# A change to a kernel

A Trainium2 kernel in raw Bass. Each change is traced through the code before it is run; then its result is given, and at the end why.

## The inputs

The reference program's inputs, by name, type and shape:

~~~text
L0_attn_x: float32 [4, 512, 128]
L0_attn_W_dq: float32 [64, 128]
L0_attn_W_uq: float32 [128, 64]
L0_attn_W_dkv: float32 [64, 128]
L0_attn_W_uk: float32 [128, 64]
L0_attn_W_uv: float32 [128, 64]
L0_attn_W_o: float32 [128, 128]
L0_ffn_router_w: float32 [128, 8]
L0_ffn_w0_kernel: float32 [8, 128, 688]
L0_ffn_w1_kernel: float32 [8, 128, 688]
L0_ffn_wo_kernel: float32 [8, 688, 128]
L1_attn_Wq: float32 [128, 128]
L1_attn_Wk: float32 [128, 128]
L1_attn_Wv: float32 [128, 128]
L1_attn_Wo: float32 [128, 128]
L1_attn_bo: float32 [128]
L1_ffn_Wr1: float32 [128, 32]
L1_ffn_br1: float32 [32]
L1_ffn_Wr2: float32 [32, 8]
L1_ffn_br2: float32 [8]
L1_ffn_Ws1: float32 [128, 512]
L1_ffn_bs1: float32 [512]
L1_ffn_Ws2: float32 [512, 128]
L1_ffn_bs2: float32 [128]
L1_ffn_We1: float32 [8, 128, 512]
L1_ffn_be1: float32 [8, 512]
L1_ffn_We2: float32 [8, 512, 128]
L1_ffn_be2: float32 [8, 128]
~~~

## The kernel

This version passes the check below. Parts that the changes do not touch are left out, as marked.

~~~python
from contextlib import ExitStack
import concourse.bass as bass
from concourse import mybir
F32 = mybir.dt.float32
F32R = mybir.dt.float32r
F16 = mybir.dt.float16
U32 = mybir.dt.uint32
I32 = mybir.dt.int32
BF16 = mybir.dt.bfloat16
ALU = mybir.AluOpType
ACT = mybir.ActivationFunctionType
AX = mybir.AxisListType.X
P = 128
BATCH, SEQ, C = 4, 512, 128
TOK = BATCH * SEQ
TILES = TOK // P
QT = SEQ // P
BLOCKS = TOK // 512
EPS = 1e-5
G, E = 8, 8
GTOK = TOK // G
CAP = (int(2.0 * GTOK / E) + 3) // 4 * 4
HID0 = 688
HCH = -(-HID0 // P)
HP = 8 * -(-HID0 // (8 * HCH))
HSZ = [min(HP, HID0 - HP * c) for c in range(HCH)]
SLOTS = E * CAP
# ... lines 28 to 31 left out
TURN = [2, 4]
RING0 = 4
EP = SLOTS // P
HID1 = 512
ICH = HID1 // P
E1 = E + 1
RH = C // 4
RING = 8
POOL_HEADS = 4
TOP = 2
STATIC = E
SLOTS1 = 256
# ... lines 44 to 49 stand in the diff
FIRST_SPARE = BLOCKS + TILE_ORDER.index(STATIC)
def spare_of(w):
    v = TILE_ORDER[w - BLOCKS] if w >= BLOCKS else 0
# ... lines 53 to 55 left out
def width(w):
    return 512 if w < BLOCKS else SLOTS1
PAIRS1 = TOP * TILES
# ... lines 59 to 65 stand in the diff
QUADS = NH // 4
UNITS = BATCH * QUADS
SCALE = float(HD) ** -0.5
# ... lines 69 to 79 left out
SPLIT_ORDER = [("up", e) for e in range(EARLY)] + [("router", 0), ("up", E)] + [("up", e) for e in range(EARLY, E)] + \
              [("down", E)] + [("down", e) for e in range(E)]
FIRST_DOWN = SPLIT_ORDER.index(("down", E))
# ... lines 83 to 89 stand in the diff
for _name, _n in CONST_PARTS:
    CONST_AT[_name] = (CONST_N, CONST_N + _n)
    CONST_N += _n
def constants():
    import numpy as np
    t = np.zeros((P, CONST_N), np.float32)
    def part(name):
        a, b = CONST_AT[name]
        return t[:, a:b]
    row = np.arange(P)[:, None]
    col = np.arange(P)[None, :]
    part("ident")[:] = row == col
    part("iota")[:] = 1 + np.arange(CAP)
    part("upper")[:] = row < col
# ... lines 104 to 110 stand in the diff
    part("e_id")[:] = np.arange(E)
    part("spare_id")[:] = np.arange(SPARE)
    part("rev")[:] = E - np.arange(E)
# ... lines 114 to 118 left out
class Chain:
    def __init__(self, eng, sem):
        self.eng, self.sem, self.n, self.i, self.per = eng, sem, 0, None, 0
    def step(self, ins):
        self.need(self.mark(ins))
    def mark(self, ins):
        ins.then_inc(self.sem, 1)
        self.n += 1
        return self.n
    def need(self, n):
        self.eng.wait_ge(self.sem, n if self.i is None else self.i * self.per + n)
# ... lines 130 to 135 left out
def program(nc, a, const, out):
    ctx = ExitStack()
    with ctx:
        where = {}
        def sb(name, shape, dt=F32):
            where[name] = -(-nc.sbuf_base // 32) * 32
            return ctx.enter_context(nc.sbuf_tensor(name, shape, dt))
        def over(name, under, skip, shape, dt):
            return nc.alloc_sbuf_tensor_at(name, shape, dt, offset=where[under] + skip)
        def sem(name):
            return ctx.enter_context(nc.semaphore(name))
        def sems(phase, names):
            return {n: sem(f"{phase}_{n}") for n in names.split()}
        K = sb("consts", [P, CONST_N])
        def const_part(name, rows=P):
            lo, hi = CONST_AT[name]
# ... lines 152 to 161 left out
        X = sb("X", [P, TILES, C])
        normed = sb("normed", [P, 2 * TOK])
        XN = normed[:, 0:TOK].rearrange("p (t c) -> p t c", t=TILES)
# ... lines 165 to 175 left out
        lg, ex, raw, eq, key, m1, rest, m2, place = [te("r_" + n) for n in
# ... lines 177 to 180 left out
        w1t, w2t, e2t, dent = [tt("t_" + n) for n in "w1 w2 e2 den".split()]
# ... lines 182 to 184 left out
        at = [(2 * HID0 + HCH * C) * n for n in range(2)]
        w_f = [warena[:, o:o + 2 * HID0].rearrange("p (k h) -> p k h", k=2) for o in at]
        wo_s = [warena[:, o + 2 * HID0:o + 2 * HID0 + HCH * C].rearrange("p (c m) -> p c m", c=HCH) for o in at]
        wide = sb("wide", [P, TILES, SLOTS])
        wide_r = over("wide_r", "wide", 0, [P, TILES, SLOTS], F32R)
        cmb = sb("cmb", [P, 4, SLOTS])
# ... lines 191 to 195 left out
        ei = sb("ei", [P, E, G, CAP])
        eo = sb("eo", [P, G, E, CAP])
# ... lines 198 to 218 left out
        h1 = eo_f[0:RH + 1, 0:TOK]
        wide_f = wide[:, :, :].rearrange("p t s -> p (t s)")
        def wide_part(k, n):
            return wide_f[:, 1024 * k:1024 * k + n]
        hid_h = over("hid_high", "wide", 0, [P, RING, 512], F32R)
        hid_f = over("hid_full", "wide", 4 * RING * 512, [P, RING, 512], F32)
# ... lines 225 to 239 stand in the diff
        spare_dl = [over(f"spare_dl{n}", u, o + 6144, [P, ICH, C], F32R) for n, (u, o) in enumerate(spare_at)]
# ... lines 241 to 255 stand in the diff
                              ("uqT", KVL, C), ("woT0", C, C), ("mqT", C, C), ("keffT", KVL, C), ("veff", KVL, C),
                              ("be1_rows", E1 * ICH, P), ("be2_rows", E1, C)):
            awk[n] = eo_f[0:rows, at:at + cols]
# ... lines 259 to 271 left out
        nm = sb("nm", [4, 2, SEQ], F32R)
# ... lines 273 to 279 left out
        o_T = over("o_T", "nm", 0, [P, 4 * P], F32)
        o_rows = ei_f[:, TOK:2 * TOK].rearrange("p (t c) -> p t c", t=TILES)
        kvT_t = eo_f[:, 0:4 * 2 * C].rearrange("p (s k d h) -> p s k d h", s=4, k=2, d=HD)
# ... lines 283 to 288 stand in the diff
        otmp = sb("otmp", [P, 16, HD])
        prepared = [(uqT, KVL, C), (woT0, C, C), (wq_rep[:, :, 0:3, :], C, C), (mqT, C, C), (keffT, KVL, C), (veff, KVL, C),
                    (wk_rep[:, :, 0:3, :], C, C), (wv[:, :], C, C)] + \
# ... lines 292 to 295 left out
        B = [pairs[n // 2][:, n % 2, :] for n in range(8)]
# ... lines 297 to 302 left out
        table = B[4][:, (2 * TILES + 1) * E:(2 * TILES + 1) * E + TABLE]
        slot = experts_of(B[4], (2 * TILES + 1) * E + TABLE, TILES)
        gates_p, key_p = [experts_of(B[5], n * TILES * E, TILES) for n in range(2)]
# ... lines 306 to 327 stand in the diff
              sems("f1", F1), sems("at1", MX)]
        PH.append(dict(PH[3]))
        for half, s in enumerate(PH):
            s["half"] = half
# ... lines 332 to 345 stand in the diff
            return n + s["pass1"] * PER1[name]
        def projected(n):
            return 2 + n if isinstance(n, int) and n < 6 else 6
# ... lines 349 to 362 left out
        def nm_dmas(eng, s, units):
            for u, j in units:
                eng.wait_ge(s["nm"], u + 1)
# ... lines 366 to 369 left out
        def _(sp):
            sp.dma_start(IDENT, const[:, 0:P]).then_inc(ident_in, 16)
            xv = a["L0_attn_x"].rearrange("b (t p) c -> p (b t) c", p=P)
            for q in range(4):
                sp.dma_start(X[:, 4 * q:4 * q + 4, :], xv[:, 4 * q:4 * q + 4, :]).then_inc(x_in, 16)
            sp.dma_start(K[:, P:], const[:, P:]).then_inc(const_in, 16)
            sp.dma_start(rw[:, :], a["L0_ffn_router_w"]).then_inc(f0_in, 16)
# ... lines 377 to 399 left out
            def experts(s):
# ... lines 401 to 403 left out
                with sp.Fori(0, E // 2 - 1) as i:
                    for n in range(2):
                        sp.wait_ge(s["up"], HCH * (2 * i + n + 1))
                        load_up(n, 2 * i + n + 2)
                        sp.wait_ge(s["down"], 2 * i + n + 1)
# ... lines 409 to 414 left out
            def mixing(s):
                with sp.Fori(0, BATCH) as i:
# ... lines 417 to 420 left out
                          .then_inc(s["o_out"], 16)
                    sp.wait_ge(s["o_out"], 64 * i + 64)
                    rows = heads_d[bass.ds(i, 1), :, :, :].rearrange("b h s d -> (b h s d)")
# ... lines 424 to 433 stand in the diff
                    for dst, src in ((spare_uh, u1h), (spare_ul, u1l)):
                        sp.dma_start(dst[r][:, :].bitcast(F32), src[:, bass.ds(e, 1), :].rearrange("p e h -> p (e h)").bitcast(F32))\
                          .then_inc(s[f"sw{r}"], 16)
                    for dst, src in ((spare_dh, d1h), (spare_dl, d1l)):
# ... lines 438 to 467 stand in the diff
            sp.wait_ge(PH[2]["up"], HCH * E)
            for e in range(E):
                sp.dma_start(d1[:, e, :, :], a[f1 + "We2"][e].rearrange("(c p) o -> p c o", p=P)).then_inc(d1_in, 16)
# ... lines 471 to 474 left out
            for q in range(4):
                sp.wait_ge(PH[5]["x"], n1(PH[5], "x", q + 1))
                sp.dma_start(out.rearrange("b (t p) c -> p (b t) c", p=P)[:, 4 * q:4 * q + 4, :],
                             X[:, 4 * q:4 * q + 4, :]).then_inc(x_out, 16)
            sp.wait_ge(x_out, 64)
        @block.gpsimd
        def _(pool):
# ... lines 482 to 486 left out
            pool.memset(m_b[:, TILES, :], 0.0).then_inc(zeros_up, 1)
            def token_low(s):
                for q in range(BLOCKS):
                    pool.wait_ge(mx0["xh"], BLOCKS * s["pass"] + q + 1)
                    pool.wait_ge(ln["xt_ps"], BLOCKS * s["half"] + q + 1)
                    part = slice(4 * q, 4 * q + 4)
# ... lines 493 to 498 left out
            def low_parts(s):
# ... lines 500 to 515 left out
                def gate(t, half):
                    rows = wide_r[:, bass.ds(t, 2), :].bitcast(F32).rearrange("p t (e c) -> p t e c", e=E)
# ... lines 518 to 559 left out
                def step(u, j, first=False, last=False):
                    if not last:
                        products(u + 1, (j + 1) % 4)
                    if not first:
                        weigh(u - 1, (j + 3) % 4)
# ... lines 565 to 576 left out
            def bias_row(s):
                pool.memset(h1[RH:RH + 1, :], 1.0).then_inc(s["ones_row"], 1)
            def split_weights():
                for n in range(EARLY, SPLITS):
                    full, hi, lo = expert_weights(n)
                    pool.wait_ge(split_h, n + 1)
                    if n == EARLY + 6:
# ... lines 584 to 586 left out
                        pool.wait_ge(PH[3]["ones_row"], 1)
                    if n >= EARLY + 4:
                        pool.wait_ge(ln["xn"], TILES * PH[3]["half"] + (4 if n < EARLY + 6 else TILES))
                    pool.tensor_tensor(lo, full, hi.bitcast(F32), ALU.subtract).then_inc(split_l, 1)
                pool.wait_ge(split_l, SPLITS)
            def mixture1(s):
                for k in range(POOL_UNITS * ICH):
# ... lines 594 to 619 stand in the diff
            values(PH[1])
            token_low(PH[2])
            first_low(PH[2])
# ... lines 623 to 628 left out
        def _(act):
            roots = 0
            def norm_std(t0, t1):
                nonlocal roots
                roots += 1
                act.wait_ge(ln["var"], roots)
                act.activation(std[:, t0:t1], std[:, t0:t1], ACT.Sqrt).then_inc(ln["std"], 1)
            def norm_block(s, q):
                act.wait_ge(ln["xt_ps"], BLOCKS * s["half"] + q + 1)
                dst = XT if s["split"] is None else XTH
                act.activation(dst[:, 512 * q:512 * q + 512], B[q % 2], ACT.Copy).then_inc(ln["xt"], 1)
# ... lines 640 to 642 left out
            def rectify(s, q):
                act.wait_ge(s["h1_ps"], n1(s, "h1_ps", q + 1))
                act.activation(h1[0:RH, 512 * q:512 * q + 512], B[2 + q % 2][0:RH, :], ACT.Relu,
                               bias=br1c[:, 0:1]).then_inc(s["h1"], 1)
            def high_weights(first, last):
                for n in range(first, last):
                    full, hi, _ = expert_weights(n)
                    if n == FIRST_DOWN:
                        act.wait_ge(d1_in, 16 * E1)
                    act.activation(hi, full, ACT.Copy).then_inc(split_h, 1)
            def take(k):
                dst, rows, cols = prepared[k]
# ... lines 655 to 659 left out
            def mixture0(s, first):
# ... lines 661 to 682 left out
                act.sem_inc(s["eo"], 2)
# ... lines 684 to 687 left out
                def high(c, i, n, first, last):
                    if c < 2:
                        rows, cc = ((HP, slice(0, HCH - 1)), (HSZ[-1], slice(HCH - 1, HCH)))[c]
# ... lines 691 to 782 left out
            def attention(s):
                norm(s)
                def hi(n, k):
# ... lines 786 to 794 left out
                def step(u, j, base, do):
                    n = base
                    for x in range(8):
                        kt, rp = x // 2, x % 2
                        q0 = P * kt
                        act.wait_ge(s["st"], 8 * u + x + 1)
                        act.activation(pt[:, kt, 2 * rp:2 * rp + 2, q0:SEQ], pairs[1 + rp][:, :, q0:SEQ],
                                       ACT.Exp, scale=SCALE).then_inc(s["exp"], 1)
                        if x in (0, 4) and "a" in do:
                            hi(n, x // 4)
                            n += 1
                        if x == 1 and "o" in do:
                            act.wait_ge(s["pv"], u)
                            act.activation(osb, B[7], ACT.Copy).then_inc(s["os"], 1)
                        if x == 2 and "m" in do:
                            max_hi(n, u + 1, (j + 1) % 4)
                            n += 1
# ... lines 812 to 829 left out
            def mixing(s):
# ... lines 831 to 843 left out
                def turned(b):
# ... lines 845 to 881 left out
        def _(dve):
# ... lines 883 to 910 left out
            def low_block(s, q):
                dve.wait_ge(ln["xt"], BLOCKS * s["half"] + q + 1)
                cols = slice(512 * q, 512 * q + 512)
# ... lines 914 to 918 left out
                dve.tensor_tensor(lg[:, :, :], lps, bc(top[:, :]), ALU.subtract).then_inc(s["shifted"], 1)
# ... lines 920 to 933 left out
            def mixture0(s, first):
# ... lines 935 to 969 left out
                with dve.Fori(0, E // 2) as i:
                    for n in range(2):
                        for c in range(HCH):
# ... lines 973 to 979 left out
                            dve.tensor_tensor(hid0_l[0:m, ring, :], hid0_f[0:m, ring, :], hid0_h[0:m, ring, :].bitcast(F32),
                                              ALU.subtract).then_inc(mx0["rest"], 1)
                            if c in TURN:
                                at = 4 * i + 2 * n + TURN.index(c)
                                dve.wait_ge(s["ct_ps"], at + 1)
# ... lines 985 to 994 left out
            def add_half(s, q, ps):
                dve.wait_ge(s["out"], q + 1)
                xq = X[:, 4 * q:4 * q + 4, :].rearrange("p t c -> p (t c)")
                ins = dve.scalar_tensor_tensor(xq, ps, 0.5, xq, ALU.mult, ALU.add)
                ins.then_inc(s["x"], 1)
# ... lines 1000 to 1005 stand in the diff
                count = ranks[:, TILES, :]
                ch.step(dve.tensor_scalar(spares[:, :], count, float(SLOTS1), None, ALU.is_gt))
                for k in range(2, TOK // SLOTS1):
# ... lines 1009 to 1015 left out
                ch.step(dve.tensor_tensor(slot, ranks[:, 0:TILES, :], place[:, :, :], ALU.add))
                ch.step(dve.tensor_tensor(slot, slot, bce(E_SLOTS), ALU.add))
                for m, at in ((m1, m1_p), (m2, m2_p)):
# ... lines 1019 to 1043 stand in the diff
                i = SPARE_ID.unsqueeze(2).to_broadcast([P, SPARE, E])
                dve.tensor_tensor(spare_to[:, :], spare_from[:, :], spares[:, :], ALU.add)
                ch.step(dve.tensor_tensor(spare_m[:, :, :], i, row(spare_from[:, :]), ALU.is_ge))
# ... lines 1047 to 1056 left out
                dve.tensor_reduce(be2o[:, :], spare_m[:, :, :], AX, ALU.add).then_inc(s["spare"], 1)
            def mixture1(s):
# ... lines 1059 to 1065 left out
                dve.tensor_tensor(m_b[:, 0:TILES, :], m1[:, :, :], m2[:, :, :], ALU.add).then_inc(s["m"], 1)
                places1(s)
                def low(w, c):
                    k = ICH * w + c
                    ring = k % RING
                    dve.wait_ge(s["silu"], n1(s, "silu", k + 1))
                    if c == ICH - 1:
                        dve.wait_ge(s["hi"], n1(s, "hi", w - POOL_UNITS + 1))
                    n = width(w)
                    dve.tensor_tensor(hid_l[:, ring, 0:n], hid_f[:, ring, 0:n], hid_h[:, ring, 0:n].bitcast(F32),
                                      ALU.subtract).then_inc(s["rest"], 1)
                def high(w):
                    k = ICH * w + ICH - 1
                    dve.wait_ge(s["silu"], n1(s, "silu", k + 1))
                    n = width(w)
                    dve.tensor_copy(hid_h[:, k % RING, 0:n], hid_f[:, k % RING, 0:n]).then_inc(s["hi"], 1)
# ... lines 1082 to 1084 left out
                def expert_out(w):
                    dve.wait_ge(s["down"], n1(s, "down", w + 1))
                    if w - BLOCKS >= 2:
                        dve.wait_ge(s["turned"], n1(s, "turned", w - 1))
                    if w == FIRST_SPARE:
                        dve.wait_ge(s["spare"], n1(s, "spare", 1))
                    dve.tensor_scalar(y_s[:, w % 2, :], B[6 + w % 2][:, 0:SLOTS1], bias(w), None, ALU.add).then_inc(s["ys"], 1)
                def take(w):
                    dve.wait_ge(s["turned"], n1(s, "turned", w + 1))
                    if w < BLOCKS:
                        xq = X[:, 4 * w:4 * w + 4, :].rearrange("p t c -> p (t c)")
# ... lines 1096 to 1104 stand in the diff
                def lows(w, between):
                    for c in range(ICH):
                        if c == ICH - 1:
# ... lines 1108 to 1126 left out
                dve.wait_ge(s["tanh"], n1(s, "tanh", 1))
                dve.tensor_scalar(w1t[:, :], e2t[:, :], 0.25, 0.25, ALU.mult, ALU.add)
                ch.step(dve.tensor_scalar(w2t[:, :], e2t[:, :], -0.25, 0.25, ALU.mult, ALU.add))
# ... lines 1130 to 1147 stand in the diff
                        norm_stats(4 * q, 4 * q + 4)
                if more:
                    norm_apply(TILES - 4, TILES, parts)
            def attention(s):
                def split(n, u, j, k):
                    dve.wait_ge(s["a_full"], n + 1)
                    dve.wait_ge(s["a_hi"], 2 * u + k + 1)
                    dst, lo = ((qs, Q_LO), (ks, K_LO))[k]
                    dve.scalar_tensor_tensor(dst[j], qk_hi[:, k, :].bitcast(F32), lo, B[projected(n)], ALU.mult, ALU.add)\
                       .then_inc(s["a_free"], 1)
                def max_lo(n, u, j):
                    dve.wait_ge(s["nm_hi"], u + 1)
                    dve.scalar_tensor_tensor(nm[:, 1, :], B[6][0:4, :], -1.0, nm[:, 0, :].bitcast(F32),
                                             ALU.mult, ALU.subtract).then_inc(s["nm"], 1)
                    dve.wait_ge(s["nm"], u + 1)
                    dve.sem_inc(s["a_free"], 1)
                def maxima(u, j, g):
                    r, blocks = MAXIMA[g]
                    dve.wait_ge(s["mx_ps"], NMAX * u + g + 1)
                    at = 0
                    for qt in blocks:
                        n = P * (qt + 1)
                        part = B[g % 2][:, at:at + n]
# ... lines 1171 to 1182 left out
                def heads_add(n, u, b, j):
                    dve.wait_ge(s["a_free"], n + 1)
                    o4 = otmp[:, :, :].rearrange("p (t r) d -> p t (r d)", r=4)
                    cols = slice(4 * HD * j, 4 * HD * (j + 1))
                    xs = X[:, bass.ds(4 * b, 4), cols]
                    dve.tensor_tensor(xs, xs, o4, ALU.add).then_inc(s["heads"], 1)
                def step(u, b, j, base, do):
                    n = base
                    for x in range(8):
                        if "b" in do:
                            maxima(u + 2, (j + 2) % 4, MAX_FIRST[x])
                        if x == 7 and "o" in do:
                            heads_add(n - 1, u - 1, b if j else b - 1, (j + 3) % 4)
                        if x in (1, 5) and "a" in do:
                            split(n, u + 3, (j + 3) % 4, x // 4)
                            n += 1
                        if x == 3 and "m" in do:
                            max_lo(n, u + 1, (j + 1) % 4)
                            n += 1
                        if x == 6 and "o" in do:
                            heads_out(n, u - 1)
                            n += 1
                        if "b" in do and x in MAX_SECOND:
                            maxima(u + 2, (j + 2) % 4, MAX_SECOND[x])
# ... lines 1207 to 1242 left out
                def step(u, j, score=True, exps=True, out=True):
                    last, summed = (j + 3) % 4, ch.n
                    if score:
                        dve.wait_ge(s["qkv"], u + 1)
                        if not (isinstance(u, int) and u < 2):
                            dve.wait_ge(s["sc_ps"], u - 1)
                        dve.tensor_tensor(*head_products(B[2 + j % 2][:, 0:(NH - POOL_HEADS) * HD], j, 0, NH - POOL_HEADS), ALU.mult).then_inc(s["made"], 1)
                    if exps:
                        dve.wait_ge(s["sc_ps"], u)
                        scores = B[4 + (j + 1) % 2][:, 0:NH * NH].rearrange("p (q k) -> p q k", q=NH)
                        top_of = ch.mark(dve.tensor_reduce(hmax[:, last, :], scores, AX, ALU.max))
                    if out:
                        ch.need(summed)
                        inverse = ch.mark(dve.reciprocal(hrec[:, (j + 2) % 4, :], hsum[:, (j + 2) % 4, :]))
                    if exps:
                        ch.need(top_of)
                        m3 = hmax[:, last, :].unsqueeze(2).to_broadcast([P, NH, NH])
                        dve.tensor_tensor(sc_t[:, last, :, :], scores, m3, ALU.subtract).then_inc(s["sub"], 1)
                    if out:
                        outputs(u - 2, (j + 2) % 4)
                        ch.need(inverse)
                        divide(u - 2, (j + 2) % 4)
                    if exps:
                        dve.wait_ge(s["ex"], u)
                        ch.mark(dve.tensor_reduce(hsum[:, last, :], pr_t[:, last, :, :], AX, ALU.add))
# ... lines 1268 to 1308 left out
        def _(pe):
# ... lines 1310 to 1320 left out
            def give(k):
                need, lhsT, rhs = gives[k]
                _, rows, cols = prepared[k]
# ... lines 1324 to 1343 left out
            def router(s, q):
# ... lines 1345 to 1350 left out
                cols = slice(512 * q, 512 * q + 512)
                parts(B[2 + q % 2][0:RH, :], wr1_h[:, :], wr1_l[:, :], XTH[:, cols], XTL[:, cols]).then_inc(s["h1_ps"], 1)
            def logits(s, q):
# ... lines 1354 to 1366 left out
            def mixture0(s, first):
# ... lines 1368 to 1407 left out
                def down(i, n, c):
# ... lines 1409 to 1471 left out
            def mixture1(s):
# ... lines 1473 to 1486 left out
                def inputs(w, c):
                    if w < BLOCKS:
                        cols = slice(512 * w, 512 * w + 512)
# ... lines 1490 to 1494 left out
                def up(w, c):
# ... lines 1496 to 1510 left out
                def down(w, c):
                    k = ICH * w + c
                    ring = k % RING
                    if c == 0 and w >= 2:
                        if w - 2 < BLOCKS:
                            pe.wait_ge(s["sh"], n1(s, "sh", w - 1))
                        else:
                            pe.wait_ge(s["ys"], n1(s, "ys", w - 1 - BLOCKS))
                    if w < POOL_UNITS:
                        pe.wait_ge(s["rest_s"], n1(s, "rest_s", k + 1))
                    else:
                        pe.wait_ge(s["rest"], n1(s, "rest", k - ICH * POOL_UNITS + 1))
# ... lines 1523 to 1531 left out
                    if c == ICH - 1:
                        ins.then_inc(s["down"], 1)
                def turn(w):
                    if w < BLOCKS:
                        pe.wait_ge(s["sh"], n1(s, "sh", w + 1))
                        src = shared_t[:, w, :]
                    else:
                        pe.wait_ge(s["ys"], n1(s, "ys", w - BLOCKS + 1))
                        src = y_s[:, w % 2, :]
                    if w > 0:
                        pe.wait_ge(s["taken"], n1(s, "taken", w))
                    for k in range(width(w) // P):
                        ins = pe.transpose(B[5][:, P * k:P * k + P], src[:, P * k:P * k + P], IDENT)
                    ins.then_inc(s["turned"], 1)
# ... lines 1546 to 1552 stand in the diff
                        pe.wait_ge(s["xl"], n1(s, "xl", v))
                    for k in range(ROWS1):
                        ins = pe.transpose(x_turned[:, P * k:P * k + P], x_t[:, r, k, :], IDENT)
                    ins.then_inc(s["xt"], 1)
# ... lines 1557 to 1559 left out
                def rank():
# ... lines 1561 to 1566 left out
                    ins.then_inc(s["ranked"], 1)
# ... lines 1568 to 1577 left out
                for n in range(PAIRS1):
                    if n % OH_CHUNK == 0:
                        pe.wait_ge(s["oh"], n1(s, "oh", n // OH_CHUNK + 1))
                    ins = pe.matmul(table, oh_b[:, n, :], oh_a[:, n, :], start=(n == 0), stop=(n == PAIRS1 - 1),
                                    skip_group_check=True)
                ins.then_inc(s["table"], 1)
# ... lines 1584 to 1605 left out
            def attention(s):
# ... lines 1607 to 1626 left out
                def rows_scores(j, g):
# ... lines 1628 to 1630 left out
                    at = 0
# ... lines 1632 to 1637 left out
                def rows(u, j, g):
# ... lines 1639 to 1667 left out
                def step(u, b, j, base, do):
                    n = base
                    pe.wait_ge(s["a_free"], base)
                    pe.wait_ge(s["nm_dma"], 32 * (u + 1))
                    for x in range(8):
                        scores(u, j, x, (u + 2, (j + 2) % 4, MAX_FIRST[x]) if "b" in do else None)
                        if x == 0 and "a" in do:
                            project(n, b + 1 if j else b, (j + 3) % 4, 0)
                            n += 1
                        if x == 2 and "m" in do:
                            max_rows(n, u + 1, (j + 1) % 4)
                            n += 1
                        if x == 4 and "a" in do:
                            project(n, b + 1 if j else b, (j + 3) % 4, 1)
                            n += 1
                        if x == 6 and "o" in do:
                            heads_turn(n, u - 1)
                            n += 1
                        if "b" in do and x in MAX_SECOND:
                            rows(u + 2, (j + 2) % 4, MAX_SECOND[x])
                        if x < 2 and "o" in do:
                            weigh(u - 1, (j + 3) % 4, *WEIGH_LAST[x])
                        if x > 2:
                            weigh(u, j, *WEIGH[x - 3])
# ... lines 1692 to 1794 left out
~~~

## The check

Each version is built for the chip and then run in the instruction-level simulator with its race detector on. The run must end, and the outputs must be finite and agree with the reference within bounds. A version can fail by a data race, a semaphore race, a deadlock, NaN or inf, wrong values, a read of memory that it has not written, or a refusal by the build. The simulator fills memory that was never written with NaN and refuses most reads of bytes that still belong to an earlier tile.

## Change 1, to the kernel above

~~~diff
--- before.py
+++ after.py
@@ -44,6 +44,7 @@
 SPARE = TOP * TOK // SLOTS1 - 1
 ROWS1 = SLOTS1 // P
 X_RING = 4
+Y_RING = 4
 TABLE = (STATIC + SPARE) * SLOTS1 // P
 UNITS1 = BLOCKS + STATIC + SPARE
 TILE_ORDER = [0, 1] + [v for n in range(6) for v in (STATIC + 2 * n, STATIC + 2 * n + 1, 2 + n)] + list(range(STATIC + 12, STATIC + SPARE))
@@ -59,7 +60,6 @@
 POOL_UNITS = BLOCKS
 OH_CHUNK = 8
 SPARE_RING = 4
-GROUPS1 = 8
 NH = 16
 HD = C // NH
 KVL = 64
@@ -83,7 +83,7 @@
 SPLITS = len(SPLIT_ORDER)
 CONST_PARTS = [("ident", P), ("upper", P), ("zeros", SEQ - P), ("mask_qk", P), ("mask_kq", P), ("rev", E),
                ("q_lo", 1), ("k_lo", 1), ("k_one", 1), ("iota", CAP),
-               ("cols", P), ("token", TILES), ("below", E * E), ("e_slots", E), ("spare_slots", E), ("e_id", E),
+               ("cols", P), ("token", TABLE), ("below", E * E), ("e_slots", E), ("spare_slots", E), ("e_id", E),
                ("spare_id", SPARE)]
 CONST_AT = {}
 CONST_N = 0
@@ -104,7 +104,7 @@
     part("mask_qk")[:] = np.where(col > row, NEG, 0.0)
     part("mask_kq")[:] = np.where(row > col, NEG, 0.0)
     part("cols")[:] = np.arange(P)
-    part("token")[:] = P * np.arange(TILES)[None, :] + row
+    part("token")[:] = P * np.arange(TABLE)[None, :] + row
     part("below")[:] = (np.arange(E)[None, :] < np.arange(E)[:, None]).reshape(-1)
     part("e_slots")[:] = SLOTS1 * np.arange(E)
     part("spare_slots")[:] = SLOTS1 * (STATIC - 1 - np.arange(E))
@@ -225,15 +225,16 @@
         hid_l = over("hid_low", "wide", 4 * RING * 512, [P, RING, 512], F32R)
         ei_f = ei[:, :, :, :].rearrange("p e g c -> p (e g c)")
         shared_t = cmb[:, :, :]
-        yk = over("y_rows", "cmb", 0, [P, 4, 4, C], F32)
+        yk = over("y_rows", "wide", 0, [P, BLOCKS, TOP, 4, C], F32)
         oh_b = over("slot_in", "ei", 0, [P, PAIRS1, P], F16)
         oh_a = over("slot_block", "ei", 8192, [P, PAIRS1, TABLE], F16)
-        y_t = over("y_turned", "ei", 0, [P, 2, ROWS1, C], F32)
+        y_t = over("y_turned", "ei", 0, [P, Y_RING, ROWS1, C], F32)
         x_t = over("x_rows", "ei", 12288, [P, X_RING, ROWS1, C], F32)
         xh = over("x_high", "ei", 18432, [P, 3, SLOTS1], F32R)
         xl = over("x_low", "ei", 21504, [P, 3, SLOTS1], F32R)
         y_s = over("y_cols", "ei", 4096, [P, 2, SLOTS1], F32)
-        spare_at = [("normed", 0), ("normed", 4 * TOK), ("cmb", 0), ("eo", 8192)]
+        sb("spare_first", [P, 4 * HID1])
+        spare_at = [("spare_first", 0), ("normed", 4 * TOK), ("cmb", 0), ("eo", 8192)]
         spare_uh = [over(f"spare_uh{n}", u, o, [P, HID1], F32R) for n, (u, o) in enumerate(spare_at)]
         spare_ul = [over(f"spare_ul{n}", u, o + 2048, [P, HID1], F32R) for n, (u, o) in enumerate(spare_at)]
         spare_dh = [over(f"spare_dh{n}", u, o + 4096, [P, ICH, C], F32R) for n, (u, o) in enumerate(spare_at)]
@@ -241,15 +242,14 @@
         m_b = sb("m_b", [P, TILES + 1, E], BF16)
         pos_u = sb("pos_u", [P, PAIRS1], U32)
         idx_u = sb("idx_u", [P, TABLE], U32)
+        idx_f = sb("idx_f", [P, TABLE])
         spares, spare_from, spare_to, spare_off = [sb(n, [P, E]) for n in ("spares", "spare_from", "spare_to", "spare_off")]
-        spare_m, spare_m2 = [sb(n, [P, SPARE, E]) for n in ("spare_m", "spare_m2")]
-        spare_w = sb("spare_w", [P, SPARE, ICH, E])
         spare_f = sb("spare_f", [P, SPARE])
         spare_e = sb("spare_e", [P, SPARE], I32)
         be1o = sb("be1o", [P, SPARE, ICH])
         be2o = sb("be2o", [P, SPARE])
-        xn_d = nc.dram_tensor("xn_d", (TOK, C), F32).ap()
-        y_d = nc.dram_tensor("y_d", ((STATIC + SPARE) * SLOTS1, C), F32).ap()
+        xs_d = nc.dram_tensor("xs_d", ((STATIC + SPARE) * SLOTS1, C), F32).ap()
+        y_d = nc.dram_tensor("y_d", (TOP * TOK + 1 + (STATIC + SPARE) * SLOTS1, C), F32).ap()
         awk, at = {}, 0
         for n, rows, cols in (("dq", KVL, C), ("uq", C, KVL), ("dkv", KVL, C), ("uk", C, KVL), ("uv", C, KVL),
                               ("o", C, C), ("q1", C, C), ("k1", C, C), ("v1", C, C), ("o1", C, C),
@@ -283,6 +283,8 @@
         q_t = eo_f[:, 1024:1024 + 4 * POOL_HEADS * HD].rearrange("p (s c) -> p s c", s=4)
         sc_t = eo_f[:, 1536:1536 + 4 * NH * NH].rearrange("p (s q k) -> p s q k", s=4, q=NH)
         pr_t = eo_f[:, 2560:2560 + 4 * NH * NH].rearrange("p (s q k) -> p s q k", s=4, q=NH)
+        spare_m, spare_m2 = [over(n, "nm", 480 * k, [P, SPARE, E], F32) for k, n in enumerate(("spare_m", "spare_m2"))]
+        spare_w = over("spare_w", "nm", 960, [P, SPARE, ICH, E], F32)
         hmax, hsum, hrec = [sb(n, [P, 4, NH]) for n in ("hmax", "hsum", "hrec")]
         heads_d = nc.dram_tensor("heads_d", (BATCH, NH, SEQ, HD), F32).ap()
         orec = sb("orec", [P, 16])
@@ -306,22 +308,23 @@
         m12_p = experts_of(B[5], 2 * TILES * E, PAIRS1)
         m1_p, m2_p = [experts_of(B[5], n * TILES * E, TILES) for n in (2, 3)]
         b_p, a_p = [B[5][:, n * PAIRS1:(n + 1) * PAIRS1] for n in range(2)]
-        token_p = B[5][:, 2 * PAIRS1:2 * PAIRS1 + TILES]
-        at = 2 * PAIRS1 + TILES
+        token_p = B[5][:, 2 * PAIRS1:3 * PAIRS1]
+        at = 3 * PAIRS1
         b_up, a_up = [B[5][:, at + n * PAIRS1:at + (n + 1) * PAIRS1].bitcast(U32) for n in range(2)]
         pos_p = B[5][:, at + 2 * PAIRS1:at + 3 * PAIRS1]
         pre_p = B[4][:, (3 * TILES + 1) * E + TABLE:(3 * TILES + 1) * E + TABLE + E * E].rearrange("p (e f) -> p e f", f=E)
+        empty_p = B[4][:, 0:TABLE]
         from_p = B[4][:, (3 * TILES + 1) * E + TABLE + E * E:(3 * TILES + 1) * E + TABLE + E * E + E]
-        x_in, ident_in, const_in, aw_in, f0_in, f1_in, consts_up, zeros_up, x_out = [
-            sem(n) for n in "x_in ident_in const_in aw_in f0_in f1_in consts_up zeros_up x_out".split()]
+        x_in, ident_in, const_in, aw_in, f0_in, f1_in, consts_up, zeros_up, slots_zero, x_out = [
+            sem(n) for n in "x_in ident_in const_in aw_in f0_in f1_in consts_up zeros_up slots_zero x_out".split()]
         vec_self, pool_self = sem("vec_self"), sem("pool_self")
         prep_ps, prep_sb = sem("prep_ps"), sem("prep_sb")
         ln = sems("ln", "var std xn xt_ps xt xl")
         split_h, split_l, d1_in = sem("split_h"), sem("split_l"), sem("d1_in")
         mx0 = sems("mx0", "xh xlo w_in0 w_in1 wo_in0 wo_in1 wh wl oh ol m1 p1 m1c p2 gates gt cmb ei el hh rest")
         F0 = ("logits shifted ex disp disp_ps up gelu hid down eo eot_ps eot ct_ps ct out x")
-        F1 = ("xn_out ones_row h1_ps h1 logits shifted ex m ranked oh table idx spare dlt tanh up silu hi rest_s rest down "
-              "sh xg0 xg1 xg2 xg3 xt xh xl ys turned taken y_out0 y_out1 sw0 sw1 sw2 sw3 yg0 yg1 yg2 yg3 got x")
+        F1 = ("pos placed ones_row h1_ps h1 logits shifted ex m ranked oh table idx spare dlt tanh up silu hi rest_s rest down "
+              "sh xg0 xg1 xg2 xg3 xt xh xl ys turned taken y_out0 y_out1 y_out2 y_out3 sw0 sw1 sw2 sw3 yg0 yg1 yg2 yg3 x")
         AT = ("v_ps v va a_full a_hi a_free mx_ps mx nm_hi nm nm_dma st exp pv os heads")
         MX = "qkv_ps qkv prod made sc_ps sub ex pv_free pv o o_out rows ot_ps ot out_ps x"
         PH = [sems("f0a", F0), sems("at0", AT), sems("f0b", F0),
@@ -332,14 +335,15 @@
             s["split"] = {3: 0, 5: 1}.get(half)
             s["pass"] = {0: 0, 2: 1}.get(half)
             s["pass1"] = {3: 0, 5: 1}.get(half)
-        PER1 = dict(xn_out=64, ones_row=1, h1_ps=4, h1=4, logits=1, shifted=1, ex=1, m=1, ranked=1, oh=PAIRS1 // OH_CHUNK, table=1, idx=1,
+        PER1 = dict(pos=1, placed=16 * PAIRS1, ones_row=1, h1_ps=4, h1=4, logits=1, shifted=1, ex=1, m=1, ranked=1, oh=PAIRS1 // OH_CHUNK, table=1, idx=1,
                     spare=1, dlt=1, tanh=1, up=ICH * UNITS1, silu=ICH * UNITS1, hi=UNITS1 - POOL_UNITS, rest_s=ICH * POOL_UNITS,
                     rest=ICH * (UNITS1 - POOL_UNITS), down=UNITS1, sh=BLOCKS, xt=STATIC + SPARE, xh=STATIC + SPARE, xl=STATIC + SPARE,
                     ys=STATIC + SPARE, turned=UNITS1, taken=UNITS1,
-                    y_out0=16 * -(-(STATIC + SPARE) // 2), y_out1=16 * ((STATIC + SPARE) // 2),
-                    yg0=128, yg1=128, yg2=128, yg3=128, got=GROUPS1, x=BLOCKS)
+                    yg0=16 * TOP, yg1=16 * TOP, yg2=16 * TOP, yg3=16 * TOP, x=BLOCKS)
         for r in range(X_RING):
-            PER1[f"xg{r}"] = 16 * ROWS1 * len(range(r, STATIC + SPARE, X_RING))
+            PER1[f"xg{r}"] = 16 * len(range(r, STATIC + SPARE, X_RING))
+        for r in range(Y_RING):
+            PER1[f"y_out{r}"] = 16 * ROWS1 * len(range(r, STATIC + SPARE, Y_RING))
         for r in range(SPARE_RING):
             PER1[f"sw{r}"] = 64 * len(range(r, SPARE, SPARE_RING))
         def n1(s, name, n):
@@ -424,10 +428,6 @@
                     sp.dma_start(o_rows[:, bass.ds(4 * i, 4), :], rows.rearrange("(t p c) -> p t c", p=P, c=C))\
                       .then_inc(s["rows"], 16)
             def mixture1(s):
-                for q in range(BLOCKS):
-                    sp.wait_ge(ln["xn"], TILES * s["half"] + 4 * q + 4)
-                    sp.dma_start(xn_d.rearrange("(t p) c -> p t c", p=P)[:, 4 * q:4 * q + 4, :], XN[:, 4 * q:4 * q + 4, :])\
-                      .then_inc(s["xn_out"], 16)
                 def spare_weights(i):
                     r = i % SPARE_RING
                     e = sp.value_load(spare_e[0:1, i:i + 1], min_val=0, max_val=E - 1)
@@ -438,30 +438,46 @@
                         sp.dma_start(dst[r][:, :, :].rearrange("p c o -> p (c o)").bitcast(F32),
                                      src[:, bass.ds(e, 1), :, :].rearrange("p e c o -> p (e c o)").bitcast(F32))\
                           .then_inc(s[f"sw{r}"], 16)
-                def y_rows(v):
-                    sp.wait_ge(s["taken"], n1(s, "taken", BLOCKS + v + 1))
+                def x_rows(v):
+                    if v >= X_RING:
+                        sp.wait_ge(s["xt"], n1(s, "xt", v - X_RING + 1))
                     rows = slice(SLOTS1 * TILE_ORDER[v], SLOTS1 * (TILE_ORDER[v] + 1))
-                    sp.dma_start(y_d[rows, :].rearrange("(s p) c -> p s c", p=P), y_t[:, v % 2, :, :])\
-                      .then_inc(s[f"y_out{v % 2}"], 16)
+                    sp.dma_start(x_t[:, v % X_RING, :, :], xs_d[rows, :].rearrange("(s p) c -> p s c", p=P))\
+                      .then_inc(s[f"xg{v % X_RING}"], 16)
                 sp.wait_ge(s["spare"], n1(s, "spare", 1))
-                sp.wait_ge(s["xn_out"], n1(s, "xn_out", 16 * BLOCKS))
-                sp.wait_ge(ln["xt_ps"], BLOCKS * (s["half"] + 1))
                 spare_weights(0)
                 sp.wait_ge(s["up"], n1(s, "up", ICH * BLOCKS))
                 spare_weights(1)
                 sp.wait_ge(s["logits"], s["pass1"] + 1)
                 spare_weights(3)
+                sp.wait_ge(s["placed"], n1(s, "placed", 16 * PAIRS1))
+                for v in range(X_RING):
+                    x_rows(v)
                 sp.wait_ge(s["turned"], n1(s, "turned", BLOCKS))
                 spare_weights(2)
+                for v in range(X_RING, X_RING + 3):
+                    x_rows(v)
                 for v in range(STATIC + SPARE):
+                    if v + X_RING + 3 < STATIC + SPARE:
+                        x_rows(v + X_RING + 3)
                     done = spare_of(BLOCKS + v)
                     if done is not None and done + SPARE_RING < SPARE:
                         sp.wait_ge(s["down"], n1(s, "down", BLOCKS + v + 1))
                         spare_weights(done + SPARE_RING)
-                    y_rows(v)
+                for r in range(Y_RING):
+                    sp.wait_ge(s[f"y_out{r}"], n1(s, f"y_out{r}", PER1[f"y_out{r}"]))
+                for q in range(BLOCKS):
+                    for k in range(TOP):
+                        rows = slice(k * (TOK + 1) + 512 * q, k * (TOK + 1) + 512 * q + 512)
+                        sp.dma_start(yk[:, q, k, :, :], y_d[rows, :].rearrange("(t p) c -> p t c", p=P))\
+                          .then_inc(s[f"yg{q}"], 16)
             experts(PH[0])
             sp.dma_start(u1[:, 0:E, :], a[f1 + "We1"].rearrange("e c i -> c e i")).then_inc(f1_in, 16)
             sp.dma_start(u1[:, E, :], a[f1 + "Ws1"]).then_inc(f1_in, 16)
+            for n in range(0, TABLE, 2):
+                sp.dma_start(xs_d[P * n:P * n + 2 * P, :].rearrange("(s p) c -> p s c", p=P),
+                             K[:, CONST_AT["zeros"][0]:CONST_AT["zeros"][0] + 2 * C].rearrange("p (s c) -> p s c", s=2))\
+                  .then_inc(slots_zero, 16)
             maxima(PH[1])
             sp.wait_ge(PH[0]["down"], E)
             experts(PH[2])
@@ -594,26 +610,21 @@
                     pool.wait_ge(s["silu"], n1(s, "silu", k + 1))
                     pool.tensor_tensor(hid_l[:, k % RING, :], hid_f[:, k % RING, :],
                                        hid_h[:, k % RING, :].bitcast(F32), ALU.subtract).then_inc(s["rest_s"], 1)
+                pool.wait_ge(s["pos"], n1(s, "pos", 1))
+                if s["pass1"] == 0:
+                    pool.wait_ge(slots_zero, 16 * TABLE // 2)
+                for t in range(TILES):
+                    for k in range(TOP):
+                        col = TILES * k + t
+                        pool.indirect_dma_start(xs_d[:, :], bass.IndirectOffsetOnAxis(ap=pos_u[:, col:col + 1], axis=0),
+                                                XN[:, t, :], None).then_inc(s["placed"], 16)
                 pool.wait_ge(s["idx"], n1(s, "idx", 1))
-                pool.wait_ge(s["xn_out"], n1(s, "xn_out", 16 * BLOCKS))
                 for v in range(STATIC + SPARE):
-                    if v >= X_RING:
-                        pool.wait_ge(s["xt"], n1(s, "xt", v - X_RING + 1))
+                    pool.wait_ge(s["taken"], n1(s, "taken", BLOCKS + v + 1))
                     for k in range(ROWS1):
                         at = ROWS1 * TILE_ORDER[v] + k
-                        pool.indirect_dma_start(x_t[:, v % X_RING, k, :], None, xn_d[:, :],
-                                                bass.IndirectOffsetOnAxis(ap=idx_u[:, at:at + 1], axis=0))\
-                            .then_inc(s[f"xg{v % X_RING}"], 16)
-                pool.wait_ge(s["y_out0"], n1(s, "y_out0", 16 * -(-(STATIC + SPARE) // 2)))
-                pool.wait_ge(s["y_out1"], n1(s, "y_out1", 16 * ((STATIC + SPARE) // 2)))
-                for g in range(GROUPS1):
-                    if g >= 4:
-                        pool.wait_ge(s["got"], n1(s, "got", g - 3))
-                    for n in range(4):
-                        col = TILES * (n % 2) + 2 * g + n // 2
-                        pool.indirect_dma_start(yk[:, g % 4, n, :], None, y_d[:, :],
-                                                bass.IndirectOffsetOnAxis(ap=pos_u[:, col:col + 1], axis=0))\
-                            .then_inc(s[f"yg{g % 4}"], 16)
+                        pool.indirect_dma_start(y_d[:, :], bass.IndirectOffsetOnAxis(ap=idx_u[:, at:at + 1], axis=0),
+                                                y_t[:, v % Y_RING, k, :], None).then_inc(s[f"y_out{v % Y_RING}"], 16)
             token_low(PH[0])
             first_low(PH[0])
             low_parts(PH[0])
@@ -1000,6 +1011,7 @@
                 dve.wait_ge(s["x"], q + 1)
             COLS, TOKEN, E_SLOTS, SPARE_SLOTS, E_ID, SPARE_ID = [
                 const_part(n) for n in "cols token e_slots spare_slots e_id spare_id".split()]
+            SLOT_ID, TOKEN = TOKEN, TOKEN[:, 0:TILES]
             BELOW = const_part("below").rearrange("p (e f) -> p e f", f=E)
             def places1(s):
                 dve.wait_ge(s["ranked"], n1(s, "ranked", 1))
@@ -1019,25 +1031,30 @@
                     ins = dve.tensor_tensor(at, slot, m[:, :, :], ALU.mult)
                 ch.step(ins)
                 ch.step(dve.tensor_reduce(pos_p, m12_p, AX, ALU.add))
-                ch.step(dve.tensor_copy(pos_u[:, :], pos_p))
+                dve.tensor_copy(pos_u[:, :], pos_p).then_inc(s["pos"], 1)
+                dve.wait_ge(s["pos"], n1(s, "pos", 1))
                 dve.tensor_scalar(b_up, pos_u[:, :], P - 1, None, ALU.bitwise_and)
                 ch.step(dve.tensor_scalar(a_up, pos_u[:, :], 7, None, ALU.logical_shift_right))
                 dve.tensor_tensor(e2t[:, :], gate1[:, :], gate2[:, :], ALU.subtract).then_inc(s["dlt"], 1)
-                dve.tensor_copy(token_p, TOKEN)
+                dve.tensor_scalar(token_p[:, 0:TILES], TOKEN, float(-TOK), None, ALU.add)
+                dve.tensor_scalar(token_p[:, TILES:PAIRS1], TOKEN, 1.0, None, ALU.add)
                 dve.tensor_copy(a_p, a_up)
                 ch.step(dve.tensor_copy(b_p, b_up))
                 for n in range(0, PAIRS1, OH_CHUNK):
                     part = slice(n, n + OH_CHUNK)
-                    t = n % TILES
                     def each(v, cols):
                         return v.unsqueeze(2).to_broadcast([P, OH_CHUNK, cols])
                     def every(v, cols):
                         return v.unsqueeze(1).to_broadcast([P, OH_CHUNK, cols])
                     ch.step(dve.tensor_tensor(oh_a[:, part, :], every(COLS[:, 0:TABLE], TABLE), each(a_p[:, part], TABLE), ALU.is_equal))
-                    dve.tensor_tensor(oh_a[:, part, :], oh_a[:, part, :], each(token_p[:, t:t + OH_CHUNK], TABLE), ALU.mult)
+                    dve.tensor_tensor(oh_a[:, part, :], oh_a[:, part, :], each(token_p[:, part], TABLE), ALU.mult)
                     dve.tensor_tensor(oh_b[:, part, :], every(COLS, P), each(b_p[:, part], P), ALU.is_equal).then_inc(s["oh"], 1)
                 dve.wait_ge(s["table"], n1(s, "table", 1))
-                dve.tensor_copy(idx_u[:, :], table).then_inc(s["idx"], 1)
+                ch.step(dve.tensor_scalar(empty_p, table, 0.0, None, ALU.is_equal))
+                ch.step(dve.scalar_tensor_tensor(empty_p, SLOT_ID, float(TOK + 1), empty_p, ALU.add, ALU.mult))
+                ch.step(dve.tensor_copy(idx_f[:, :], table))
+                ch.step(dve.scalar_tensor_tensor(empty_p, idx_f[:, :], float(TOK), empty_p, ALU.add, ALU.add))
+                dve.tensor_copy(idx_u[:, :], empty_p).then_inc(s["idx"], 1)
             def spares1(s):
                 def row(v):
                     return v.unsqueeze(1).to_broadcast([P, SPARE, E])
@@ -1096,9 +1113,9 @@
                         dve.scalar_tensor_tensor(xq, B[5], 0.5, xq, ALU.mult, ALU.add).then_inc(s["taken"], 1)
                         return
                     v = w - BLOCKS
-                    if v >= 2:
-                        dve.wait_ge(s[f"y_out{v % 2}"], n1(s, f"y_out{v % 2}", 16 * (v // 2)))
-                    dve.tensor_copy(y_t[:, v % 2, :, :].rearrange("p s c -> p (s c)"), B[5][:, 0:SLOTS1]).then_inc(s["taken"], 1)
+                    if v >= Y_RING:
+                        dve.wait_ge(s[f"y_out{v % Y_RING}"], n1(s, f"y_out{v % Y_RING}", 16 * ROWS1 * (v // Y_RING)))
+                    dve.tensor_copy(y_t[:, v % Y_RING, :, :].rearrange("p s c -> p (s c)"), B[5][:, 0:SLOTS1]).then_inc(s["taken"], 1)
                 def inputs(w):
                     dve.wait_ge(s["xh"], n1(s, "xh", w - BLOCKS + 1))
                     dve.tensor_tensor(xl[:, w % 3, :], x_turned, xh[:, w % 3, :].bitcast(F32), ALU.subtract).then_inc(s["xl"], 1)
@@ -1130,18 +1147,16 @@
                 dve.wait_ge(s["taken"], n1(s, "taken", UNITS1))
                 more = s["half"] + 1 < len(PH)
                 for q in range(BLOCKS):
-                    for g in (2 * q, 2 * q + 1):
-                        dve.wait_ge(s[f"yg{g % 4}"], n1(s, f"yg{g % 4}", 64 * (g // 4 + 1)))
-                        for k, w in enumerate((w1t, w2t)):
-                            for n in range(2):
-                                t = 2 * g + n
-                                ins = dve.scalar_tensor_tensor(X[:, t, :], yk[:, g % 4, 2 * n + k, :], w[:, t:t + 1], X[:, t, :],
-                                                               ALU.mult, ALU.add)
-                            if k == 0:
-                                ch.step(ins)
-                        ins.then_inc(s["got"], 1)
-                    dve.wait_ge(s["got"], n1(s, "got", 2 * q + 2))
-                    dve.sem_inc(s["x"], 1)
+                    dve.wait_ge(s[f"yg{q}"], n1(s, f"yg{q}", 16 * TOP))
+                    for k, w in enumerate((w1t, w2t)):
+                        for n in range(4):
+                            t = 4 * q + n
+                            ins = dve.scalar_tensor_tensor(X[:, t, :], yk[:, q, k, n, :], w[:, t:t + 1], X[:, t, :],
+                                                           ALU.mult, ALU.add)
+                        if k == 0:
+                            ch.step(ins)
+                    ins.then_inc(s["x"], 1)
+                    dve.wait_ge(s["x"], n1(s, "x", q + 1))
                     if more:
                         if q > 0:
                             norm_apply(4 * q - 4, 4 * q, parts)
@@ -1546,7 +1561,7 @@
                 def turn_in(w):
                     v = w - BLOCKS
                     r = v % X_RING
-                    pe.wait_ge(s[f"xg{r}"], n1(s, f"xg{r}", 16 * ROWS1 * (v // X_RING + 1)))
+                    pe.wait_ge(s[f"xg{r}"], n1(s, f"xg{r}", 16 * (v // X_RING + 1)))
                     if v == 0:
                         pe.wait_ge(s["idx"], n1(s, "idx", 1))
                     else:
~~~

### Trace

1. Hunks in order.
- Y_RING=4 added, GROUPS1 dropped; "token" grows from 16 to TABLE=46 columns.
- yk moves from "cmb" to "wide" as [P,4,2,4,C]; y_t has 4 slots at ei 0; new "spare_first" replaces ("normed",0).
- idx_f added; spare_m, spare_m2, spare_w overlay "nm"; xn_d becomes xs_d; y_d has 4097+5888 rows.
- B[5]: token_p is 32 wide, later parts shift; empty_p = B[4] 0:46.
- Semaphores: +slots_zero, pos, placed, y_out2, y_out3; −xn_out, got; PER1 altered.
- SP: zero-fills xs_d, loads x_t with plain DMAs, reads yk plainly. Pool: scatters XN to xs_d and y_t to y_d.
- DVE: signed tokens, empty rows, adds by block. PE: xg counts 16 per tile.

2. Sizes. SPARE=15, TABLE=46, CAP=64, SLOTS=512. wide is 32768 B; yk takes 16384 B, exactly hid_h. ei is 16384 B: y_t 0..4096, y_s 4096..6144, x_t 12288..16384: disjoint. nm holds 4096 B; 480+480+1920 = 2880 B fits. spare_first is 8192 B and dl ends at 6144+2048 = 8192.

3. Space. Growth is 8192 + about 300 − 2880, near 5.6 KB. Many allocations are left out, so no total can be formed. Semaphores: F1 has 46, F0 twice 16, AT 16, MX 16, and about 45 global ones: near 155.

4. Is the index arithmetic right? Tokens for k=0 are −2048..−1, for k=1 they are 1..2048; all are exact in F16 and never 0. After `table`, empty = (table==0); then (slot+2049)*empty; then table+2048+that. k=0 gives 0..2047, k=1 gives 2049..4096, empty gives 4097+slot, at most 9984 in 9985 rows. Every destination is unique. The yk read `k * (TOK + 1) + 512 * q` covers 0..2047 and 2049..4096, matching `t = 4 * q + n`.

5. Are the new DVE operands legal? `scalar_tensor_tensor(empty_p, SLOT_ID, ..., empty_p` has one PSUM input, and the next has idx_f in SBUF plus empty_p. The Trainium skill's PSUM page allows at most one PSUM tensor input to VectorE; copying table to idx_f meets that. Writes are 4-byte. Each dependent op has a ch.step between.

6. Does empty_p hit something live? Table is at 264..310 of B[4], slot 310..438, pre_p 438..502, from_p 502..510. Columns 0:46 hold the router logits of early tiles, consumed by `softmax` earlier; count is in the TILES row of `ranks`, beyond 46. PE's first turn_in waits `idx`, which comes after these ops. In B[5] the parts end at 96+96 = 192, under m12_p at 256.

7. xs_d written before being read? 23 zero DMAs of 256 rows give 23*16 = 368, and Pool waits `16 * TABLE // 2` = 368. The source "zeros" has 384 columns and 256 are read. SP has passed the waits of experts(PH[0]), whose dispatch follows const loading. In pass 1 unfilled rows hold old finite rows, and their results go to rows past 4096.

8. Scatter: `placed` gets 32 DMAs × 16 = 512; SP waits the full 512 before x_rows(0). XN must survive until then. Slot 0 no longer lies on XN, and slot 1 begins at byte 8192, after XN's 8192 B. The next XN write is the following norm, after SP→xg→PE→taken on DVE. SP's removed xt_ps and xn_out waits protected only XN's bytes as far as printed.

9. xg ring: v=0..3 unguarded, v=4 waits xt≥1, v=22 waits xt≥19. One DMA per slot is in flight, and PE waits 16*(v//4+1): 16 at v=0, 32 at v=4, 96 at v=22, which matches 6 uses of slot 2. In pass 1 the offset is 16*count. No mixed increments.

10. Could SP stall the ring? SP waits turned≥4 before x_rows(4). Tiles 0..3 are already issued; turn_in(4) before turn(3) would be needed for a cycle. The exact PE order is left out. At v=2 SP waits xt≥6, then down, then loads spare 4, needed at tile 8. At v=14 it waits xt≥18 and loads spare 12 for tile 20; at v=15 xt≥19 and spare 13 for tile 21; at v=17 no x_rows remains. Each need lies ahead of the tile turned, so no cycle shows.

11. y ring. Pool waits taken≥4+v+1 and issues 2 scatters; DVE at v=4 waits y_out0≥32, at v=22 y_out2≥160 (five uses). SP ends at 32*6=192 for r=0..2 and 160 for r=3. Both DMAs of a slot are waited together. Pool waits placed-side `pos` before `idx`, both from DVE in that order; DVE's take does not precede idx.

12. yk over hid_h. SP writes after all y_out, hence after the last taken, turned, ys and down: PE's last hid_h read is over. After that, does anyone write wide while DVE reads q=1..3? Mixing uses lie in left-out lines. The printed attention starts with norm(s), whose last block needs norm_apply after q=3; if mixing does likewise, engines are held behind the last yk read. Not decidable further.

13. Two scatters in flight to xs_d or y_d: unordered by any wait. The skill requires unique indices within one DMA, and nothing orders DMAs across engines, yet all rows differ, so bytes never meet: slots in xs_d are distinct, rows in y_d are distinct by step 4. Cross-pass reuse of y_d is ordered through yg, DVE and the next pass's taken; idx_u reuse goes through y_out→SP→yg→DVE.

14. Combining: yg{q} gets 2 DMAs = 32, waited in full; k=0 ends in ch.step before k=1; `x` is incremented by the last op and waited as q+1. This matches PER1 x=BLOCKS. Overlaid spare_m on nm: nm and o_T are used only in attention phases, which the layer order separates from spares1.

15. Forecast. No printed line fails. The riskiest new access is the yk load over hid_h, closed by the four y_out waits; residual risks are SBUF space, hidden users of wide or nm, and how scatters to one DRAM tensor are judged. A pass is expected.

Verdict before the run: it passes the check (chance of passing: 69 in 100).

### Result

The version passed the check. It also gave the right result on a Trainium2 chip.

## Why change 1 passed

A near version failed with a data race:

~~~text
PsumBankConflict: PSUM bank conflict (core 0): DVE WRITE(banks2) and the earlier PE WRITE(banks2) both use PSUM bank 5, partitions 0-31, and nothing orders them: the earlier instruction is PE instruction #2967 and engine DVE is only synchronized with PE instructions through #2963.
Prior Instruction I-10456 :  PE Matmult out=[dt.float32@banks2_set+896:[[1024, 128], [1, 128]]] in=[dt.float32@consts_set:[[1248, 128], [1, 128]], dt.float32@cmb_set+384:[[2048, 128], [1, 128]]] start_tensor_calc=True stop_tensor_calc=True is_transpose=True tile_size=(128, 128) tile_position=(0, 0)  update:S[f1_turned]++1
[cut]
~~~

From that version to this one:

~~~diff
--- before.py
+++ after.py
@@ -313,6 +313,6 @@
         b_up, a_up = [B[5][:, at + n * PAIRS1:at + (n + 1) * PAIRS1].bitcast(U32) for n in range(2)]
         pos_p = B[5][:, at + 2 * PAIRS1:at + 3 * PAIRS1]
-        empty_p = B[5][:, at + 3 * PAIRS1:at + 3 * PAIRS1 + TABLE]
         pre_p = B[4][:, (3 * TILES + 1) * E + TABLE:(3 * TILES + 1) * E + TABLE + E * E].rearrange("p (e f) -> p e f", f=E)
+        empty_p = B[4][:, 0:TABLE]
         from_p = B[4][:, (3 * TILES + 1) * E + TABLE + E * E:(3 * TILES + 1) * E + TABLE + E * E + E]
         x_in, ident_in, const_in, aw_in, f0_in, f1_in, consts_up, zeros_up, slots_zero, x_out = [
~~~

The place most easily broken is the scratch `empty_p`. DVE writes it after `dve.wait_ge(s["table"], ...)`, at a point where PE has finished the table matmuls and may run on into `turn(0)`, which transposes `shared_t[:, 0, :]` into `B[5]`. `turn(0)` waits only for `sh`, since its `taken` wait applies to `w > 0`, and the message below shows that this leaves it unordered against DVE's write.

The near version placed `empty_p` in `B[5]`. Its message names bank 5 and PE I-10456, whose output `banks2_set+896` and source `cmb_set+384` are the fourth transpose of `turn(0)`, updating `f1_turned`. DVE was synchronized only through #2963, four instructions before #2967, likely the last table matmul. The DVE instruction is not named; likely it is the `is_equal` write of `empty_p`.

The line `empty_p = B[4][:, 0:TABLE]` moves the scratch to the bank of `table`. DVE already had to read that bank between `table` and `idx`, and PE's first `turn_in` waits for `idx`. The other DVE scratch in `B[5]` that `places1` is shown to use is finished before the last `oh`, which PE awaits before `table`. Disjoint columns would not help: the rule, from the message and the Trainium skill's PSUM page, is bank and quadrant, not address. PE's other uses of `B[4]` are left out.

The trace in hindsight. The forecast was right. Step 6 decided it: it placed `empty_p` in `B[4]` and named the `idx` wait of the first `turn_in`. It examined live columns and did not name the rival, `turn(0)` writing `B[5]` while DVE computes the empty rows, so the bank rule itself was not argued. Steps 3, 6, 8, 10 and 12 rested partly on left-out lines: the space total, the `ranks` layout, XN's next write, PE's tile order and later users of `wide`. The pass settles that the space suffices, that the simulated run meets no deadlock, and that the scatters and the overlays on `nm` and `wide` raise no race in the check.

To carry over. When new VectorE scratch is put in PSUM, list every TensorE write and every ScalarE read or write to that whole bank that can run between the last semaphore VectorE waited on and the next one it gives; free columns in the bank do not make it safe.
